# Group-normalised linear attention with output projection, bias and residual, fp32

A Trainium2 kernel in raw Bass, and a series of changes to it. Each change is traced through the code, then its result is given.

The kernel walks 16 images, each cut into eight chunks of 512 tokens held in `x_nat`. For an image the tensor engine transposes the chunks into `ps_t`, from which the scalar and vector engines make `xt_hi` and `xt_lo`, then forms keys in the two halves of `ps_k`; the scalar engine takes exponentials against a running maximum, and the vector engine rescales and sums the context in `acc` and `z`. `combine` folds context, weights, group statistics and the residual into one matrix `m_hi` plus `m_lo`, and `emit` applies it chunk by chunk and adds `bias` into a two-half `o_stage`. While the outputs of one image are emitted, the next image is transposed and its statistics are taken. Cross-engine order comes from counted semaphores, whose thresholds grow with `b` in the image loop, among them one `x_loaded` per chunk and one `stored` per half of `o_stage`.

## The reference

~~~python
import numpy as np
import jax
import jax.numpy as jnp
def _softmax(x, axis=-1):
    return jax.nn.softmax(x, axis=axis)
def _gelu(x):
    return jax.nn.gelu(x, approximate=True)
def _silu(x):
    return jax.nn.silu(x)
def _sigmoid(x):
    return jax.nn.sigmoid(x)
def _layernorm(x, axis=-1, eps=1e-5):
    m = jnp.mean(x, axis=axis, keepdims=True)
    v = jnp.var(x, axis=axis, keepdims=True)
    return (x - m) / jnp.sqrt(v + eps)
def _scatter_add(tgt, idx, src, axis=0):
    return tgt.at[idx].add(src)
def _segment_sum(src, seg, n):
    return jax.ops.segment_sum(src, seg, n)
kernel_name = 'mk_conv_preact_d1_conv_nhwc256_90a124'
def setup_inputs(seed: int = 0):
    np.random.seed(seed)
    _w = jnp.asarray
    def _rec_inputs():
        import jax
        import jax.numpy as jnp
        _gk = jax.random.key(seed)
        x = -0.0003929 + 0.9999 * jax.random.normal(jax.random.fold_in(_gk, 1), (16, 64, 64, 256), jnp.float32)
        return x
    x = _rec_inputs()
    def _L0_conv_setup():
        import jax, jax.numpy as jnp
        import numpy as np
        B, H, W, C = (16, 64, 64, 256)
        key = jax.random.key(seed)
        k1, k2, k3 = jax.random.split(key, 3)
        x = jax.random.normal(k1, (B, H, W, C), dtype=jnp.float32)
        W_qkv = jax.random.normal(k2, (C, 3 * C), dtype=jnp.float32) / np.sqrt(C)
        W_out = jax.random.normal(k3, (C, C), dtype=jnp.float32) / np.sqrt(C)
        b_out = jnp.zeros((C,), dtype=jnp.float32)
        return {'x': x, 'W_qkv': W_qkv, 'W_out': W_out, 'b_out': b_out}
    _L0_conv_all = _L0_conv_setup()
    _L0_conv_in = {k: v for k, v in _L0_conv_all.items() if k in ('W_qkv', 'W_out', 'b_out', )}
    del _L0_conv_all
    return {
        "x": x,
        "L0_conv_W_qkv": _L0_conv_in["W_qkv"],
        "L0_conv_W_out": _L0_conv_in["W_out"],
        "L0_conv_b_out": _L0_conv_in["b_out"],
    }
def reference(x, L0_conv_W_qkv, L0_conv_W_out, L0_conv_b_out):
    import jax
    import jax.numpy as jnp
    def _L0_conv_ref(x, W_qkv, W_out, b_out):
        import jax, jax.numpy as jnp
        import numpy as np
        B, H, W, C = (16, 64, 64, 256)
        b, h, w, c = x.shape
        n = h * w
        qkv = jnp.einsum('bhwc,cd->bhwd', x, W_qkv)
        q, k, v = jnp.split(qkv, 3, axis=-1)
        q = q.reshape(b, n, c).transpose(0, 2, 1)
        k = k.reshape(b, n, c).transpose(0, 2, 1)
        v = v.reshape(b, n, c).transpose(0, 2, 1)
        k = jax.nn.softmax(k, axis=-1)
        context = jnp.einsum('bdn,ben->bde', k, v)
        out = jnp.einsum('bde,bdn->ben', context, q)
        out = out.reshape(b, c, h, w).transpose(0, 2, 3, 1)
        return jnp.einsum('bhwc,cd->bhwd', out, W_out) + b_out
    def _gn(v, G=32, eps=1e-5):
        B_, H_, W_, C_ = v.shape
        g = v.reshape(B_, H_, W_, G, C_ // G)
        m = jnp.mean(g, axis=(1, 2, 4), keepdims=True)
        s = jnp.var(g, axis=(1, 2, 4), keepdims=True)
        return ((g - m) / jnp.sqrt(s + eps)).reshape(v.shape)
    def _ln_c(v, eps=1e-6):
        m = jnp.mean(v, axis=-1, keepdims=True)
        s = jnp.var(v, axis=-1, keepdims=True)
        return (v - m) / jnp.sqrt(s + eps)
    def _ln_t(v, eps=1e-5):
        m = jnp.mean(v, axis=-1, keepdims=True)
        s = jnp.var(v, axis=-1, keepdims=True)
        return (v - m) / jnp.sqrt(s + eps)
    def _to_tokens(v):
        B_, H_, W_, C_ = v.shape
        return v.reshape(B_, H_ * W_, C_)
    def _from_tokens(t, like):
        return t.reshape(like.shape)
    x = x + _L0_conv_ref(_gn(x), L0_conv_W_qkv, L0_conv_W_out, L0_conv_b_out)
    return x
_drawn_inputs = setup_inputs
def setup_inputs(seed=0):
    import zlib
    import numpy as np
    out = dict(_drawn_inputs(seed))
    spreads = {'L0_conv_b_out': (0.0, 0.1)}
    factors = {}
    for name, (base, spread) in spreads.items():
        noise = np.random.default_rng([zlib.crc32(name.encode()), seed]).standard_normal(out[name].shape)
        drawn = base * np.exp(spread * noise) if base else spread * noise
        out[name] = jnp.asarray(drawn.astype(out[name].dtype))
    for name, factor in factors.items():
        out[name] = (out[name] * factor).astype(out[name].dtype)
    return out
~~~

## The kernel

This version passes the check below.

~~~python
from contextlib import ExitStack
import concourse.bass as bass
from concourse import mybir
ALU = mybir.AluOpType
ACT = mybir.ActivationFunctionType
AX_X = mybir.AxisListType.X
F32 = mybir.dt.float32
F32R = mybir.dt.float32r
P = 128
GROUPS = 32
EPS = 1e-5
TILES = 4
CH = TILES * P
def build(nc: bass.Bass, x: bass.AP, w_qkv: bass.AP, w_out: bass.AP, b_out: bass.AP, out: bass.AP):
    B, H, W, C = x.shape
    NCH = H * W // CH
    CB = C // P
    GC = C // GROUPS
    assert CB == 2 and NCH == 8 and P % GC == 0
    x_chunks = x.rearrange("b h w c -> (b h w) c").rearrange("(g p t) c -> g p (t c)", p=P, t=TILES)
    out_chunks = out.rearrange("b h w c -> (b h w) c").rearrange("(g p t) c -> g p (t c)", p=P, t=TILES)
    with ExitStack() as ctx:
        def sb(name, shape, dt=F32):
            return ctx.enter_context(nc.sbuf_tensor(name, shape, dt))
        def psum(name, shape):
            return ctx.enter_context(nc.psum_tensor(name, shape, F32))
        def sem(name):
            return ctx.enter_context(nc.semaphore(name))
        x_nat = sb("x_nat", [P, NCH, TILES * C])
        xt_hi = sb("xt_hi", [P, NCH, CB, CH], F32R)
        xt_lo = sb("xt_lo", [P, NCH, CB, CH], F32R)
        x_hi = sb("x_hi", [P, 2, TILES * C], F32R)
        x_lo = sb("x_lo", [P, 2, TILES * C], F32R)
        e_dn = sb("e_dn", [P, 2, CB, CH])
        e_hi = sb("e_hi", [P, 2, 2 * C], F32R)
        e_lo = sb("e_lo", [P, 2, 2 * C], F32R)
        o_stage = sb("o_stage", [P, 2, TILES * C])
        wqkv = sb("wqkv", [P, CB, 3 * C])
        wo = sb("wo", [P, CB, C])
        wv_t = sb("wv_t", [P, CB, C])
        wq_t = sb("wq_t", [P, CB, C])
        wvo = sb("wvo", [P, CB, C])
        wq_sum = sb("wq_sum", [P, C])
        b_row = sb("b_row", [1, C])
        b_tile = sb("b_tile", [P, C])
        ones = sb("ones", [P, P])
        ident = sb("ident", [P, P])
        eye = sb("eye", [P, CB, C])
        grp = sb("grp", [P, P])
        neg_half = sb("neg_half", [P, CB])
        bn = sb("bn", [P, CB, NCH, 6])
        mv = sb("mv", [P, CB, 2])
        wait_holder = sb("wait_holder", [P, 1])
        dev = sb("dev", [P, CB])
        dev2 = sb("dev2", [P, CB])
        var2 = sb("var2", [P, CB])
        neg_mean = sb("neg_mean", [P, CB])
        var_eps = sb("var_eps", [P, CB])
        rstd = sb("rstd", [P, CB])
        neg_mean_bc = sb("neg_mean_bc", [P, CB, P])
        wk_hi = sb("wk_hi", [P, CB, C], F32R)
        wk_lo = sb("wk_lo", [P, CB, C], F32R)
        wvo_r = sb("wvo_r", [P, CB, C])
        cmax = sb("cmax", [P, NCH, CB])
        neg_max = sb("neg_max", [P, NCH, CB])
        max_step = sb("max_step", [P, NCH, CB])
        alpha = sb("alpha", [P, NCH, CB])
        e_sum = sb("e_sum", [P, NCH, CB])
        z = sb("z", [P, CB])
        z_old = sb("z_old", [P, NCH, CB])
        rz = sb("rz", [P, CB])
        acc = sb("acc", [P, CB, C])
        u_sb = sb("u_sb", [P, CB, C])
        m_full = sb("m_full", [P, CB, C])
        m_hi = sb("m_hi", [P, CB, C], F32R)
        m_lo = sb("m_lo", [P, CB, C], F32R)
        m_diff = sb("m_diff", [P, CB, C])
        bias = sb("bias", [P, C])
        ps_k = psum("ps_k", [P, 2, CB, CH])
        ps_t = psum("ps_t", [P, 2, 2 * C])
        ps_a = psum("ps_a", [P, CB, C])
        ps_s = psum("ps_s", [P, 2 * C])
        w_loaded = sem("w_loaded")
        x_loaded = [sem(f"x_loaded{p}") for p in range(NCH)]
        stored = [sem(f"stored{i}") for i in range(2)]
        filled = sem("filled")
        eye_zero = sem("eye_zero")
        consts_ready = sem("consts_ready")
        eye_ready = sem("eye_ready")
        setup_ps = sem("setup_ps")
        setup_sb = sem("setup_sb")
        xt_ps_ready = sem("xt_ps_ready")
        xt_hi_ready = sem("xt_hi_ready")
        xt_lo_ready = sem("xt_lo_ready")
        mv_ready = sem("mv_ready")
        mean_ps = sem("mean_ps")
        mean_read = sem("mean_read")
        dev2_ready = sem("dev2_ready")
        var2_ready = sem("var2_ready")
        var_ps = sem("var_ps")
        var_eps_ready = sem("var_eps_ready")
        rstd_ready = sem("rstd_ready")
        wk_hi_ready = sem("wk_hi_ready")
        wk_ready = sem("wk_ready")
        scaled_ready = sem("scaled_ready")
        k_ready = sem("k_ready")
        cmax_ready = sem("cmax_ready")
        shift_ready = sem("shift_ready")
        step_ready = sem("step_ready")
        alpha_ready = sem("alpha_ready")
        e_ready = sem("e_ready")
        et_ready = sem("et_ready")
        e_hi_ready = sem("e_hi_ready")
        e_lo_ready = sem("e_lo_ready")
        x_hi_ready = sem("x_hi_ready")
        x_lo_ready = sem("x_lo_ready")
        a_ready = sem("a_ready")
        a_added = sem("a_added")
        z_old_ready = sem("z_old_ready")
        z_ready = sem("z_ready")
        rz_ready = sem("rz_ready")
        a_norm = sem("a_norm")
        u_ps = sem("u_ps")
        u_ready = sem("u_ready")
        m_ps = sem("m_ps")
        m_full_ready = sem("m_full_ready")
        m_hi_ready = sem("m_hi_ready")
        m_ready = sem("m_ready")
        m_diff_ready = sem("m_diff_ready")
        bias_ps = sem("bias_ps")
        bias_ready = sem("bias_ready")
        r_ready = sem("r_ready")
        o_ready = sem("o_ready")
        halves = ((0, 0), (0, 1), (1, 0))
        block = ctx.enter_context(nc.Block())
        @block.sync
        def _(sp):
            sp.dma_start(x_nat[:, 0, :], x_chunks[0]).then_inc(x_loaded[0], 16)
            sp.dma_start(wqkv[:], w_qkv.rearrange("(j p) n -> p j n", p=P)).then_inc(w_loaded, 16)
            sp.dma_start(wo[:], w_out.rearrange("(j p) n -> p j n", p=P)).then_inc(w_loaded, 16)
            sp.dma_start(b_row[:], b_out.rearrange("(a n) -> a n", a=1)).then_inc(w_loaded, 16)
            for p in range(1, NCH):
                sp.dma_start(x_nat[:, p, :], x_chunks[p]).then_inc(x_loaded[p], 16)
            def load_image(b):
                for p in range(NCH):
                    sp.wait_ge(x_lo_ready, b * NCH + (p + 1))
                    sp.dma_start(x_nat[:, p, :], x_chunks[bass.ds(b * NCH + (NCH + p), 1)].rearrange(
                        "a p n -> (a p) n")).then_inc(x_loaded[p], 16)
            def store_image(b):
                for p in range(NCH):
                    sp.wait_ge(o_ready, b * NCH + (p + 1))
                    sp.dma_start(out_chunks[bass.ds(b * NCH + p, 1)].rearrange("a p n -> (a p) n"),
                                 o_stage[:, p % 2, :]).then_inc(stored[p % 2], 16)
            with sp.Fori(0, B - 1) as b:
                load_image(b)
                store_image(b)
            store_image(B - 1)
            for s in stored:
                sp.wait_ge(s, 16 * B * NCH // 2)
        @block.gpsimd
        def _(pool):
            nc.gpsimd.memset(ones[:], 1.0).then_inc(consts_ready, 1)
            nc.gpsimd.memset(neg_half[:], -0.5).then_inc(consts_ready, 1)
            nc.gpsimd.memset(ident[:], 0.0).then_inc(filled, 1)
            pool.wait_ge(filled, 1)
            nc.gpsimd.affine_select(out=ident[:], in_=ident[:], compare_op=ALU.not_equal, fill=1.0, base=0,
                                    pattern=[[-1, P]], channel_multiplier=1).then_inc(consts_ready, 1)
            nc.gpsimd.memset(grp[:], 1.0 / GC).then_inc(filled, 1)
            pool.wait_ge(filled, 2)
            g3 = grp[:].rearrange("p (g i) -> p g i", i=GC)
            nc.gpsimd.affine_select(out=g3, in_=g3, compare_op=ALU.is_ge, fill=0.0, base=0,
                                    pattern=[[-GC, P // GC], [0, GC]], channel_multiplier=1).then_inc(filled, 1)
            pool.wait_ge(filled, 3)
            nc.gpsimd.affine_select(out=g3, in_=g3, compare_op=ALU.is_ge, fill=0.0, base=GC - 1,
                                    pattern=[[GC, P // GC], [0, GC]], channel_multiplier=-1).then_inc(consts_ready, 1)
            def rstd_of(b):
                pool.wait_ge(var_eps_ready, b + 1)
                nc.gpsimd.tensor_tensor(rstd[:], var_eps[:], neg_half[:], ALU.pow).then_inc(rstd_ready, 1)
            rstd_of(0)
            with pool.Fori(0, B - 1) as b:
                rstd_of(b + 1)
        @block.tensor
        def _(pe):
            def turn(b, p):
                pe.wait_ge(x_loaded[p], b * 16 + 16)
                if not (isinstance(b, int) and b == 0 and p == 0):
                    pe.wait_ge(xt_lo_ready, b * NCH + p)
                for c in range(CB):
                    for t in range(TILES):
                        last = nc.tensor.transpose(ps_t[:, c, t * P:(t + 1) * P],
                                                   x_nat[:, p, t * C + c * P:t * C + (c + 1) * P], ident[:])
                last.then_inc(xt_ps_ready, 1)
            def stats(b):
                pe.wait_ge(mv_ready, b + 1)
                nc.tensor.matmul(ps_s[:, 0:CB], grp[:], mv[:, :, 0], start=True, stop=True).then_inc(mean_ps, 1)
                pe.wait_ge(var2_ready, b + 1)
                nc.tensor.matmul(ps_s[:, CB:2 * CB], grp[:], var2[:], start=True, stop=True).then_inc(var_ps, 1)
            def keys(b, j):
                for d in range(CB):
                    n = 0
                    for ws, xs in halves:
                        for c in range(CB):
                            last = nc.tensor.matmul(ps_k[:, j % 2, d, :],
                                                    (wk_hi, wk_lo)[ws][:, c, d * P:(d + 1) * P],
                                                    (xt_hi, xt_lo)[xs][:, j, c, :],
                                                    start=(n == 0), stop=(n == 3 * CB - 1))
                            n += 1
                last.then_inc(k_ready, 1)
            def turn_e(b, j, h):
                for u in range(2):
                    t = 2 * h + u
                    for d in range(CB):
                        last = nc.tensor.transpose(ps_t[:, h, u * C + d * P:u * C + (d + 1) * P],
                                                   e_dn[:, j % 2, d, t * P:(t + 1) * P], ident[:])
                last.then_inc(et_ready, 1)
            def gather(b, j, h):
                pe.wait_ge(e_lo_ready, b * (2 * NCH) + (2 * j + h + 1))
                if h == 0:
                    pe.wait_ge(x_lo_ready, b * NCH + (j + 1))
                    pe.wait_ge(a_added, b * NCH + j)
                for u in range(2):
                    t = 2 * h + u
                    for d in range(CB):
                        for n, (es, xs) in enumerate(halves):
                            first = h == 0 and u == 0 and d == 0 and n == 0
                            final = h == 1 and u == 1 and n == 2
                            last = nc.tensor.matmul(ps_a[:, d, :],
                                                    (e_hi, e_lo)[es][:, h, u * C + d * P:u * C + (d + 1) * P],
                                                    (x_hi, x_lo)[xs][:, j % 2, t * C:(t + 1) * C],
                                                    start=first, stop=final, skip_group_check=True)
                if h == 1:
                    last.then_inc(a_ready, 1)
            def attend(b):
                pe.wait_ge(wk_ready, b + 1)
                pe.wait_ge(xt_lo_ready, b * NCH + NCH)
                pe.wait_ge(o_ready, b * NCH)
                keys(b, 0)
                for j in range(NCH):
                    if j + 1 < NCH:
                        if j >= 1:
                            pe.wait_ge(e_ready, b * NCH + j)
                        keys(b, j + 1)
                    pe.wait_ge(e_ready, b * NCH + (j + 1))
                    if j >= 1:
                        pe.wait_ge(e_lo_ready, b * (2 * NCH) + (2 * j - 1))
                    turn_e(b, j, 0)
                    if j >= 1:
                        gather(b, j - 1, 1)
                    turn_e(b, j, 1)
                    gather(b, j, 0)
                gather(b, NCH - 1, 1)
            def combine(b):
                pe.wait_ge(a_norm, b + 1)
                for c in range(CB):
                    for d in range(CB):
                        last = nc.tensor.matmul(ps_s[:, c * C:(c + 1) * C], acc[:, d, c * P:(c + 1) * P],
                                                wq_t[:, d, :], start=(c == 0 and d == 0), stop=(d == CB - 1),
                                                skip_group_check=True)
                last.then_inc(u_ps, 1)
                pe.wait_ge(u_ready, b + 1)
                pe.wait_ge(scaled_ready, b + 1)
                for i in range(CB):
                    for c in range(CB):
                        last = nc.tensor.matmul(ps_a[:, i, :], u_sb[:, c, i * P:(i + 1) * P], wvo_r[:, c, :],
                                                start=(i == 0 and c == 0), stop=(c == CB - 1),
                                                skip_group_check=True)
                last.then_inc(m_ps, 1)
            def bias_row(b):
                pe.wait_ge(m_diff_ready, b + 1)
                for c in range(CB):
                    last = nc.tensor.matmul(ps_s[:, 0:C], neg_mean_bc[:, c, :], m_diff[:, c, :],
                                            start=(c == 0), stop=(c == CB - 1))
                last.then_inc(bias_ps, 1)
            def emit(b, p):
                if p == 0:
                    pe.wait_ge(m_ready, b + 1)
                if p >= 2:
                    pe.wait_ge(o_ready, b * NCH + (p - 1))
                for t in range(TILES):
                    n = 0
                    for xs, ms in halves:
                        for c in range(CB):
                            last = nc.tensor.matmul(ps_k[:, p % 2, t // 2, (t % 2) * C:(t % 2 + 1) * C],
                                                    (xt_hi, xt_lo)[xs][:, p, c, t * P:(t + 1) * P],
                                                    (m_hi, m_lo)[ms][:, c, :],
                                                    start=(t % 2 == 0 and n == 0), stop=(n == 3 * CB - 1),
                                                    skip_group_check=True)
                            n += 1
                last.then_inc(r_ready, 1)
            pe.wait_ge(consts_ready, 4)
            pe.wait_ge(w_loaded, 48)
            for i, first_col in enumerate((0, 2 * C)):
                for n in range(CB):
                    for c in range(CB):
                        last = nc.tensor.transpose(
                            ps_k[:, i, n, c * P:(c + 1) * P],
                            wqkv[:, c, first_col + n * P:first_col + (n + 1) * P], ident[:])
                last.then_inc(setup_ps, 1)
            pe.wait_ge(setup_sb, 2)
            for c in range(CB):
                for e in range(CB):
                    last = nc.tensor.matmul(ps_k[:, 0, c, 0:C], wv_t[:, e, c * P:(c + 1) * P], wo[:, e, :],
                                            start=(e == 0), stop=(e == CB - 1))
            last.then_inc(setup_ps, 1)
            for d in range(CB):
                nc.tensor.matmul(ps_k[:, 1, 0, 0:C], ones[:], wq_t[:, d, :], start=(d == 0), stop=(d == CB - 1))
            nc.tensor.matmul(ps_k[:, 1, 1, 0:C], ones[0:1, :], b_row[:], start=True, stop=True).then_inc(setup_ps, 1)
            for p in range(NCH):
                turn(0, p)
            stats(0)
            pe.wait_ge(setup_sb, 5)
            with pe.Fori(0, B - 1) as b:
                attend(b)
                combine(b)
                for p in range(NCH):
                    emit(b, p)
                    if p == 0:
                        bias_row(b)
                    turn(b + 1, p)
                stats(b + 1)
            attend(B - 1)
            combine(B - 1)
            for p in range(NCH):
                emit(B - 1, p)
                if p == 0:
                    bias_row(B - 1)
        @block.scalar
        def _(act):
            def turn(b, p):
                act.wait_ge(xt_ps_ready, b * NCH + (p + 1))
                nc.scalar.activation(xt_hi[:, p, :, :], ps_t[:], ACT.Copy).then_inc(xt_hi_ready, 1)
            def e_high(b, j, h):
                act.wait_ge(et_ready, b * (2 * NCH) + (2 * j + h + 1))
                nc.scalar.activation(e_hi[:, h, :], ps_t[:, h, :], ACT.Copy).then_inc(e_hi_ready, 1)
            def x_high(b, j):
                if j >= 2:
                    act.wait_ge(a_ready, b * NCH + (j - 1))
                nc.scalar.activation(x_hi[:, j % 2, :], x_nat[:, j, :], ACT.Copy).then_inc(x_hi_ready, 1)
            def exps(b, j):
                act.wait_ge(shift_ready, b * NCH + (j + 1))
                for d in range(CB):
                    last = nc.scalar.activation(e_dn[:, j % 2, d, :], ps_k[:, j % 2, d, :], ACT.Exp,
                                                bias=neg_max[:, j, d:d + 1], accum_out=e_sum[:, j, d:d + 1])
                last.then_inc(e_ready, 1)
                if j >= 1:
                    act.wait_ge(step_ready, b * (NCH - 1) + j)
                    nc.scalar.activation(alpha[:, j, :], max_step[:, j, :], ACT.Exp).then_inc(alpha_ready, 1)
            def attend(b):
                for j in range(NCH):
                    if j >= 1:
                        e_high(b, j - 1, 0)
                        e_high(b, j - 1, 1)
                    if j == 0:
                        act.wait_ge(x_lo_ready, b * NCH)
                        for p in range(NCH):
                            act.wait_ge(x_loaded[p], b * 16 + 16)
                    x_high(b, j)
                    exps(b, j)
                e_high(b, NCH - 1, 0)
                e_high(b, NCH - 1, 1)
            for p in range(NCH):
                turn(0, p)
            with act.Fori(0, B - 1) as b:
                attend(b)
                for p in range(NCH):
                    turn(b + 1, p)
            attend(B - 1)
        @block.vector
        def _(dve):
            def turn(b, p):
                dve.wait_ge(xt_hi_ready, b * NCH + (p + 1))
                for c in range(CB):
                    nc.vector.bn_stats(bn[:, c, p, :], ps_t[:, c, :])
                nc.vector.tensor_tensor(xt_lo[:, p, :, :], ps_t[:], xt_hi[:, p, :, :].bitcast(F32),
                                        ALU.subtract).then_inc(xt_lo_ready, 1)
            def stats(b):
                dve.wait_ge(xt_lo_ready, b * NCH + NCH)
                nc.vector.memset(wait_holder[:], 0.0)
                for c in range(CB):
                    last = nc.vector.bn_aggr(mv[:, c, :], bn[:, c, :, :].rearrange("p k s -> p (k s)"))
                last.then_inc(mv_ready, 1)
                dve.wait_ge(mean_ps, b + 1)
                nc.vector.tensor_tensor(dev[:], mv[:, :, 0], ps_s[:, 0:CB], ALU.subtract)
                nc.vector.tensor_scalar(neg_mean[:], ps_s[:, 0:CB], -1.0, None, ALU.mult).then_inc(mean_read, 1)
                dve.wait_ge(mean_read, b + 1)
                nc.vector.tensor_tensor(dev2[:], dev[:], dev[:], ALU.mult).then_inc(dev2_ready, 1)
                dve.wait_ge(dev2_ready, b + 1)
                nc.vector.tensor_tensor(var2[:], dev2[:], mv[:, :, 1], ALU.add).then_inc(var2_ready, 1)
                dve.wait_ge(var_ps, b + 1)
                nc.vector.tensor_scalar(var_eps[:], ps_s[:, CB:2 * CB], EPS, None, ALU.add).then_inc(var_eps_ready, 1)
                dve.wait_ge(rstd_ready, b + 1)
                for c in range(CB):
                    last = nc.vector.tensor_scalar(wk_hi[:, c, :], wqkv[:, c, C:2 * C], rstd[:, c:c + 1], None,
                                                   ALU.mult)
                last.then_inc(wk_hi_ready, 1)
                dve.wait_ge(wk_hi_ready, b + 1)
                for c in range(CB):
                    last = nc.vector.scalar_tensor_tensor(out=wk_lo[:, c, :], in0=wqkv[:, c, C:2 * C],
                                                          scalar=rstd[:, c:c + 1], in1=wk_hi[:, c, :].bitcast(F32),
                                                          op0=ALU.mult, op1=ALU.subtract)
                last.then_inc(wk_ready, 1)
                for c in range(CB):
                    nc.vector.tensor_scalar(wvo_r[:, c, :], wvo[:, c, :], rstd[:, c:c + 1], None, ALU.mult)
                    last = nc.vector.tensor_scalar(neg_mean_bc[:, c, :], ones[:], neg_mean[:, c:c + 1], None,
                                                   ALU.mult)
                last.then_inc(scaled_ready, 1)
            def chunk_max(b, j):
                dve.wait_ge(k_ready, b * NCH + (j + 1))
                nc.vector.tensor_reduce(cmax[:, j, :], ps_k[:, j % 2, :, :], AX_X, ALU.max).then_inc(cmax_ready, 1)
            def shift(b, j):
                dve.wait_ge(cmax_ready, b * NCH + (j + 1))
                if j == 0:
                    nc.vector.tensor_scalar(neg_max[:, 0, :], cmax[:, 0, :], -1.0, None, ALU.mult).then_inc(shift_ready, 1)
                    return
                nc.vector.scalar_tensor_tensor(out=neg_max[:, j, :], in0=cmax[:, j, :], scalar=-1.0,
                                               in1=neg_max[:, j - 1, :], op0=ALU.mult,
                                               op1=ALU.min).then_inc(shift_ready, 1)
                dve.wait_ge(shift_ready, b * NCH + (j + 1))
                nc.vector.tensor_tensor(max_step[:, j, :], neg_max[:, j, :], neg_max[:, j - 1, :],
                                        ALU.subtract).then_inc(step_ready, 1)
            def e_low(b, j, h):
                dve.wait_ge(e_hi_ready, b * (2 * NCH) + (2 * j + h + 1))
                nc.vector.tensor_tensor(e_lo[:, h, :], ps_t[:, h, :], e_hi[:, h, :].bitcast(F32),
                                        ALU.subtract).then_inc(e_lo_ready, 1)
            def add_a(b, j):
                dve.wait_ge(a_ready, b * NCH + (j + 1))
                if j == 0:
                    nc.vector.tensor_copy(z[:], e_sum[:, 0, :]).then_inc(z_ready, 1)
                    nc.vector.tensor_copy(acc[:], ps_a[:]).then_inc(a_added, 1)
                    return
                dve.wait_ge(alpha_ready, b * (NCH - 1) + j)
                dve.wait_ge(a_added, b * NCH + j)
                nc.vector.tensor_tensor(z_old[:, j, :], z[:], alpha[:, j, :], ALU.mult).then_inc(z_old_ready, 1)
                for d in range(CB):
                    last = nc.vector.scalar_tensor_tensor(out=acc[:, d, :], in0=acc[:, d, :],
                                                          scalar=alpha[:, j, d:d + 1], in1=ps_a[:, d, :],
                                                          op0=ALU.mult, op1=ALU.add)
                last.then_inc(a_added, 1)
                dve.wait_ge(z_old_ready, b * (NCH - 1) + j)
                nc.vector.tensor_tensor(z[:], z_old[:, j, :], e_sum[:, j, :], ALU.add).then_inc(z_ready, 1)
            def x_low(b, j):
                dve.wait_ge(x_hi_ready, b * NCH + (j + 1))
                nc.vector.tensor_tensor(x_lo[:, j % 2, :], x_nat[:, j, :], x_hi[:, j % 2, :].bitcast(F32),
                                        ALU.subtract).then_inc(x_lo_ready, 1)
            def attend(b):
                for j in range(NCH):
                    chunk_max(b, j)
                    if j >= 1:
                        e_low(b, j - 1, 0)
                    shift(b, j)
                    if j >= 2:
                        add_a(b, j - 2)
                    if j >= 1:
                        e_low(b, j - 1, 1)
                    x_low(b, j)
                e_low(b, NCH - 1, 0)
                add_a(b, NCH - 2)
                e_low(b, NCH - 1, 1)
                add_a(b, NCH - 1)
            def combine(b):
                dve.wait_ge(z_ready, b * NCH + NCH)
                nc.vector.reciprocal(rz[:], z[:]).then_inc(rz_ready, 1)
                dve.wait_ge(rz_ready, b + 1)
                for d in range(CB):
                    last = nc.vector.tensor_scalar(acc[:, d, :], acc[:, d, :], rz[:, d:d + 1], None, ALU.mult)
                last.then_inc(a_norm, 1)
                dve.wait_ge(u_ps, b + 1)
                for c in range(CB):
                    last = nc.vector.scalar_tensor_tensor(out=u_sb[:, c, :], in0=wq_sum[:],
                                                          scalar=neg_mean[:, c:c + 1],
                                                          in1=ps_s[:, c * C:(c + 1) * C],
                                                          op0=ALU.mult, op1=ALU.add)
                last.then_inc(u_ready, 1)
                dve.wait_ge(m_ps, b + 1)
                for i in range(CB):
                    last = nc.vector.scalar_tensor_tensor(out=m_full[:, i, :], in0=ps_a[:, i, :],
                                                          scalar=rstd[:, i:i + 1], in1=eye[:, i, :],
                                                          op0=ALU.mult, op1=ALU.add)
                last.then_inc(m_full_ready, 1)
                dve.wait_ge(m_full_ready, b + 1)
                nc.vector.tensor_copy(m_hi[:], m_full[:]).then_inc(m_hi_ready, 1)
                dve.wait_ge(m_hi_ready, b + 1)
                nc.vector.tensor_tensor(m_lo[:], m_full[:], m_hi[:].bitcast(F32), ALU.subtract).then_inc(m_ready, 1)
                nc.vector.tensor_tensor(m_diff[:], m_full[:], eye[:], ALU.subtract).then_inc(m_diff_ready, 1)
            def bias_row(b):
                dve.wait_ge(bias_ps, b + 1)
                nc.vector.tensor_tensor(bias[:], ps_s[:, 0:C], b_tile[:], ALU.add).then_inc(bias_ready, 1)
                dve.wait_ge(bias_ready, b + 1)
            def emit(b, p):
                if p == 0:
                    bias_row(b)
                dve.wait_ge(r_ready, b * NCH + (p + 1))
                dve.wait_ge(stored[p % 2], b * (16 * NCH // 2) + 16 * (p // 2))
                nc.vector.tensor_tensor(
                    o_stage[:, p % 2, :].rearrange("p (t c) -> p t c", t=TILES),
                    ps_k[:, p % 2, :, :].rearrange("p g (u c) -> p (g u) c", u=2),
                    bias[:].unsqueeze(1).broadcast_to([P, TILES, C]), ALU.add).then_inc(o_ready, 1)
            nc.vector.memset(eye[:], 0.0).then_inc(eye_zero, 1)
            dve.wait_ge(eye_zero, 1)
            dve.wait_ge(consts_ready, 4)
            for c in range(CB):
                last = nc.vector.tensor_copy(eye[:, c, c * P:(c + 1) * P], ident[:])
            last.then_inc(eye_ready, 1)
            for i, to in enumerate((wq_t, wv_t)):
                dve.wait_ge(setup_ps, i + 1)
                nc.vector.tensor_copy(to[:], ps_k[:, i, :, 0:C]).then_inc(setup_sb, 1)
            dve.wait_ge(setup_ps, 3)
            nc.vector.tensor_copy(wvo[:], ps_k[:, 0, :, 0:C]).then_inc(setup_sb, 1)
            dve.wait_ge(setup_ps, 4)
            nc.vector.tensor_copy(wq_sum[:], ps_k[:, 1, 0, 0:C]).then_inc(setup_sb, 1)
            nc.vector.tensor_copy(b_tile[:], ps_k[:, 1, 1, 0:C]).then_inc(setup_sb, 1)
            dve.wait_ge(setup_sb, 5)
            dve.wait_ge(eye_ready, 1)
            for p in range(NCH):
                turn(0, p)
            stats(0)
            with dve.Fori(0, B - 1) as b:
                attend(b)
                combine(b)
                for p in range(NCH):
                    emit(b, p)
                    turn(b + 1, p)
                stats(b + 1)
            attend(B - 1)
            combine(B - 1)
            for p in range(NCH):
                emit(B - 1, p)
_INS = ["x", "L0_conv_W_qkv", "L0_conv_W_out", "L0_conv_b_out"]
def kernel(**inputs):
    import numpy as np
    import concourse.bacc as bacc
    from concourse.bass_utils import run_bass_kernel_spmd
    nc = bacc.Bacc("TRN2", target_bir_lowering=False, num_devices=1)
    arrays, args = {}, []
    for name in _INS:
        a = np.ascontiguousarray(inputs[name])
        arrays[f"in_{name}_dram"] = a
        args.append(nc.dram_tensor(f"in_{name}_dram", a.shape, mybir.dt.from_np(a.dtype), kind="ExternalInput").ap())
    o = nc.dram_tensor("out_0_dram", inputs["x"].shape, F32, kind="ExternalOutput").ap()
    build(nc, *args, o)
    r = run_bass_kernel_spmd(nc, [arrays], core_ids=[0])
    return r.results[0]["out_0_dram"]
~~~

## The check

Each version is built for the chip and then run in the instruction-level simulator with its race detector on. The run must end, and the outputs must be finite and agree with the reference within bounds. A version can fail by a data race (a PSUM bank conflict among them), a semaphore race, a deadlock, NaN or inf, wrong values, a read of memory that it has not written, or a refusal by the build. The simulator fills memory that was never written with NaN and refuses most reads of bytes that still belong to an earlier tile.

## Change 1, to the kernel above

~~~diff
--- before.py
+++ after.py
@@ -495,6 +495,8 @@
                     o_stage[:, p % 2, :].rearrange("p (t c) -> p t c", t=TILES),
                     ps_k[:, p % 2, :, :].rearrange("p g (u c) -> p (g u) c", u=2),
                     bias[:].unsqueeze(1).broadcast_to([P, TILES, C]), ALU.add).then_inc(o_ready, 1)
+            for s in stored:
+                dve.sem_inc(s, 16)
             nc.vector.memset(eye[:], 0.0).then_inc(eye_zero, 1)
             dve.wait_ge(eye_zero, 1)
             dve.wait_ge(consts_ready, 4)
~~~

The vector engine's program now starts by adding 16 to each semaphore in `stored`, while every wait on those semaphores keeps its threshold. Two things are to be checked: whether `emit`'s wait on `stored[p % 2]` still means the previous store out of that half of `o_stage` has landed, and whether the sync engine's final waits on `stored` still cover the last store of each half.

The store of chunk `p` reads half `p % 2` of `o_stage` and carries `.then_inc(stored[p % 2], 16)`. In `emit(0, 2)` the vector engine waits for `b * (16 * NCH // 2) + 16 * (p // 2)`, which is 16, and then rewrites half 0. The new `dve.sem_inc(s, 16)` has already put `stored[0]` at 16, and the store of chunk 0 moves it from 16 to 32. The wait therefore passes while that DMA may still be reading.

The other waits ahead of this write, among them those on `r_ready`, `bias_ps`, `bias_ready` and `xt_hi_ready`, count compute work, and the tensor engine's `turn(1, p)` behind them waits for loads into `x_nat`. None of them counts a finished store, so the write and the store's read race on `o_stage`.

The closing wait asks for 16 × 16 × 8 / 2 = 1024. The added 16 and 63 stores already make 1024, so the 64th store of each half is not covered. That second fault lies after sixteen images; the overwrite comes at the third chunk of the first.

Verdict: it fails with a data race.

Result: the version failed with a data race.

~~~text
RaceCondition: Single-core race (core 0)
WRITE(o_stage) without proper synchronization with prior op READ(o_stage) that updates stored0 to 32, but this WRITE only waited on stored0 >= 0. The prior op is SDMA packets on HWDGE queue of SP (qSPDynamicHW) engines 0,1,2,3,4,5,6,7,8,9,10,11,12,13,14,15 (#19 on engine 0).
Prior Instruction I-153 :  SP DMACopy out=[dt.float32@out_0_dram_set:R[SP_tmp_151][[1024, 128], [1, 1024]], R64[SP_bcreg1_lo:SP_bcreg1_hi]] in=[dt.float32@o_stage_set:[[2048, 128], [1, 1024]], R64[SP_bcreg1_lo:SP_bcreg1_hi]] queue=qSPDynamicHW mode=Copy oob_is_err=True cce_op=AluOpType.bypass single_packet=False ant_dge_precooked=True  update:S[stored0]+=16
[cut]
~~~

## Change 2, to the kernel above

~~~diff
--- before.py
+++ after.py
@@ -156,7 +156,7 @@
                 store_image(b)
             store_image(B - 1)
             for s in stored:
-                sp.wait_ge(s, 16 * B * NCH // 2)
+                sp.wait_ge(s, 16 * (B * NCH // 2 + 1))
         @block.gpsimd
         def _(pool):
             nc.gpsimd.memset(ones[:], 1.0).then_inc(consts_ready, 1)
@@ -217,7 +217,8 @@
                 pe.wait_ge(e_lo_ready, b * (2 * NCH) + (2 * j + h + 1))
                 if h == 0:
                     pe.wait_ge(x_lo_ready, b * NCH + (j + 1))
-                    pe.wait_ge(a_added, b * NCH + j)
+                    if j >= 1:
+                        pe.wait_ge(a_added, b * NCH + j)
                 for u in range(2):
                     t = 2 * h + u
                     for d in range(CB):
@@ -490,11 +491,13 @@
                 if p == 0:
                     bias_row(b)
                 dve.wait_ge(r_ready, b * NCH + (p + 1))
-                dve.wait_ge(stored[p % 2], b * (16 * NCH // 2) + 16 * (p // 2))
+                dve.wait_ge(stored[p % 2], b * (16 * NCH // 2) + 16 * (p // 2 + 1))
                 nc.vector.tensor_tensor(
                     o_stage[:, p % 2, :].rearrange("p (t c) -> p t c", t=TILES),
                     ps_k[:, p % 2, :, :].rearrange("p g (u c) -> p (g u) c", u=2),
                     bias[:].unsqueeze(1).broadcast_to([P, TILES, C]), ALU.add).then_inc(o_ready, 1)
+            for s in stored:
+                dve.sem_inc(s, 16)
             nc.vector.memset(eye[:], 0.0).then_inc(eye_zero, 1)
             dve.wait_ge(eye_zero, 1)
             dve.wait_ge(consts_ready, 4)
~~~

The vector engine adds 16 to each `stored` semaphore at its start, `emit` and the final sync waits ask for 16 more, and `gather` skips its `a_added` wait at `j == 0`. Two things are to be checked: whether `combine`'s reads of `ps_a` are ordered before the next image's first `gather`, and whether each raised `stored` threshold is reached exactly when the store it guards has landed.

In `combine(b - 1)` the vector engine reads `ps_a` into `m_full`, and the second of the two reads raises `m_full_ready`. The copy to `m_hi` waits for it, `m_lo` waits for `m_hi_ready`, and `m_lo` raises `m_ready` to `b`. On the tensor engine `emit(b - 1, 0)` waits for that value and stands before `attend(b)`. `gather(b, 0, 0)` therefore follows those reads, and also the earlier `add_a` reads on the same FIFO vector queue. At image 0 the skipped wait compared with 0; for `j >= 1` it remains.

Before chunk `p` of image `b`, a half has had n = 4b + p // 2 stores. The initial 16 plus 16n equals `b * (16 * NCH // 2) + 16 * (p // 2 + 1)`. The next store of that half cannot be issued before this `emit` raises `o_ready`, so besides the initial 16 only the earlier n stores feed the count; the Trainium skill's DMA page says the full 16 means all data landed. The closing threshold is 16 × 65 = 1040, which is 16 plus 64 stores of 16.

Verdict: it passes the check.

Result: the version passed the check.

## Change 3, on top of change 2

~~~diff
--- before.py
+++ after.py
@@ -234,7 +234,6 @@
             def attend(b):
                 pe.wait_ge(wk_ready, b + 1)
                 pe.wait_ge(xt_lo_ready, b * NCH + NCH)
-                pe.wait_ge(o_ready, b * NCH)
                 keys(b, 0)
                 for j in range(NCH):
                     if j + 1 < NCH:
@@ -352,7 +351,6 @@
                         e_high(b, j - 1, 0)
                         e_high(b, j - 1, 1)
                     if j == 0:
-                        act.wait_ge(x_lo_ready, b * NCH)
                         for p in range(NCH):
                             act.wait_ge(x_loaded[p], b * 16 + 16)
                     x_high(b, j)
~~~

The tensor engine's `attend` loses its wait on `o_ready`, and the scalar engine's `attend` loses its wait on `x_lo_ready` at `j == 0`. Two things are to be checked: whether the remaining waits order the previous image's last `emit` reads of `ps_k` before `keys` overwrites it, and whether they order that image's last `x_low` and `gather` reads of `x_hi` before `x_high` rewrites it.

`emit(b - 1, 6)` and `emit(b - 1, 7)` on the vector engine are the last readers of the two halves of `ps_k`. After them on that engine come `turn(b, 7)` and `stats(b)`, whose last `wk_lo` instruction raises `wk_ready` to `b + 1`. The Trainium skill's PSUM page calls VectorE's queue strict FIFO, so `pe.wait_ge(wk_ready, b + 1)` stands behind both reads. It precedes `keys(b, 0)` and `keys(b, 1)`. For image 0 the dropped wait compared with 0, and `pe.wait_ge(setup_sb, 5)` covers the setup copies.

`x_high(b, 0)` and `x_high(b, 1)` rewrite both halves of `x_hi`. The scalar engine still waits for all eight `x_loaded[p]` at `b * 16 + 16`. Those loads are issued after `sp.wait_ge(x_lo_ready, b * NCH + (p + 1))` in `load_image(b - 1)`, which for `p = 7` demands 8b, all of that image's `x_low` work. The last `gather` raises `a_ready` to 8b; `add_a`, then `a_norm`, gate the tensor engine's `combine(b - 1)`. `turn(b, p)` follows that, and the scalar engine's own `turn` waits for its `xt_ps_ready`.

Verdict: it passes the check.

Result: the version passed the check.

## Change 4, to the kernel above

~~~diff
--- before.py
+++ after.py
@@ -233,7 +233,6 @@
             def attend(b):
                 pe.wait_ge(wk_ready, b + 1)
                 pe.wait_ge(xt_lo_ready, b * NCH + NCH)
-                pe.wait_ge(o_ready, b * NCH)
                 keys(b, 0)
                 for j in range(NCH):
                     if j + 1 < NCH:
~~~

The tensor engine's `attend` no longer waits on `o_ready` before it issues `keys(b, 0)`. Two things are to be checked: whether the wait on `wk_ready` orders the previous image's last `emit` reads of `ps_k` before `keys(b, 0)` and `keys(b, 1)` write both halves, and whether the first pass of `attend`, which follows the setup matmuls into `ps_k`, is ordered after the vector engine's setup copies.

The vector engine's `emit(b - 1, p)` reads `ps_k[:, p % 2, :, :]`, so chunks 6 and 7 are the last reads of the two halves. In its loop body each `emit` is followed by `turn`, and after all eight pairs comes `stats(b)`, where the second `wk_lo` instruction raises `wk_ready` to `b + 1`. The Trainium skill's PSUM page describes VectorE's queue as strict FIFO, so that increment stands behind both reads. `pe.wait_ge(wk_ready, b + 1)` opens `attend(b)`, ahead of `keys(b, 0)` into half 0 and `keys(b, 1)` into half 1. The `attend(B - 1)` after the loop starts with the same wait, fed by the loop's last `stats`.

For image 0 the dropped wait compared `o_ready` with 0. The setup results in `ps_k` are read by five vector copies, into `wq_t`, `wv_t`, `wvo`, `wq_sum` and `b_tile`, each raising `setup_sb` by 1. The tensor engine executes `pe.wait_ge(setup_sb, 5)` just before its `Fori`, so all five copies are complete before the first `keys` writes.

Verdict: it passes the check.

Result: the version passed the check.

## Change 5, to the kernel above

~~~diff
--- before.py
+++ after.py
@@ -156,7 +156,7 @@
                 store_image(b)
             store_image(B - 1)
             for s in stored:
-                sp.wait_ge(s, 16 * B * NCH // 2)
+                sp.wait_ge(s, 16 * (B * NCH // 2 + 1))
         @block.gpsimd
         def _(pool):
             nc.gpsimd.memset(ones[:], 1.0).then_inc(consts_ready, 1)
~~~

The sync engine's closing waits on the two `stored` semaphores now ask for 16 more than before, and nothing else is edited. Two things are to be checked: whether `emit`'s unedited waits on `stored[p % 2]` still protect each half of `o_stage` until its store has landed, and whether the increments made on each `stored` semaphore add up to `16 * (B * NCH // 2 + 1)`.

Before `emit(b, p)` writes half `p % 2`, that half has had 4b + p // 2 stores of 16 each. The wait `b * (16 * NCH // 2) + 16 * (p // 2)` equals exactly that sum, and the next store cannot be issued until this `emit` raises `o_ready`. Each half therefore stays protected. The highest threshold, at `b = 15` and `p = 6` or `7`, is 960 + 48 = 1008, which 63 stores supply, so the vector engine gets through every image.

Each `stored` semaphore rises only through `.then_inc(stored[p % 2], 16)` in `store_image`. The `Fori` runs it for 15 images and the call after it for the sixteenth. With four stores per half per image, that is 64 stores and 64 × 16 = 1024. The closing wait asks for `16 * (B * NCH // 2 + 1)`, which is 16 × 65 = 1040. When the sync engine reaches it, its own stores are the sole source of the count and all 64 are already issued. They bring `stored[0]` to 1024, 16 short, so the sync engine's program never ends.

Verdict: it deadlocks.

Result: the version deadlocked.

~~~text
DeadlockException: Deadlock detected!
simulate(): machine quiescent with 5 timeline(s) still parked — deadlock:
  The program has branches, so an instruction said to be still to come may never run.
  Core 0: SP is stuck at I-215 (EventSemaphore, just after kernel.py:152): stored0 (Sem109) is 1024 and must be >= 1040. Everything found on this core that adds to it has run; SP I-211 (DMACopy, kernel.py:152) is the last in program order.
  Core 0: PL is stuck at I-2710 (EventSemaphore): barrier_Pool_Activation_PE_DVE_SP_gather (Sem96) is 3 and must be >= 4. SP I-2707 (Drain, just after kernel.py:152) would add 1, but comes 2 instructions after I-215, where SP is stuck.
[cut]
~~~
